# Re-timing the attention epilogue, the output-projection steps and the FFN chain, with separate scratch for the residual statistics

A Trainium2 kernel in raw Bass, reviewed for correctness before it was run.

## The reference

~~~python
import numpy as np
import jax
import jax.numpy as jnp
def _softmax(x, axis=-1):
    return jax.nn.softmax(x, axis=axis)
def _gelu(x):
    return jax.nn.gelu(x, approximate=True)
def _silu(x):
    return jax.nn.silu(x)
def _sigmoid(x):
    return jax.nn.sigmoid(x)
def _layernorm(x, axis=-1, eps=1e-05):
    m = jnp.mean(x, axis=axis, keepdims=True)
    v = jnp.var(x, axis=axis, keepdims=True)
    return (x - m) / jnp.sqrt(v + eps)
def _scatter_add(tgt, idx, src, axis=0):
    return tgt.at[idx].add(src)
def _segment_sum(src, seg, n):
    return jax.ops.segment_sum(src, seg, n)
kernel_name = 'mk_xattn_ffn_d1_seqx_r4_475a6a'
def setup_inputs(seed: int=0):
    np.random.seed(seed)
    _w = jnp.asarray
    def _rec_inputs():
        import jax
        import jax.numpy as jnp
        _rk = jax.random.key(seed)
        x = -0.000125 + 0.9999 * jax.random.normal(jax.random.fold_in(_rk, 1), (2, 512, 512), jnp.float32)
        _lenS = 512 - jax.random.randint(jax.random.fold_in(_rk, 7), (2,), 0, max(1, 512 // 4) + 1, jnp.int32)
        _lenS2 = 1024 - jax.random.randint(jax.random.fold_in(_rk, 8), (2,), 0, max(1, 1024 // 4) + 1, jnp.int32)
        _ctx_2048P = jax.random.normal(jax.random.fold_in(_rk, 11), (2, 16, 512), jnp.float32)
        _ctx_2048c = jax.random.dirichlet(jax.random.fold_in(_rk, 511), 0.3 * jnp.ones((16,), jnp.float32), (2, 1024))
        _ctx_2048t = jnp.einsum('bsk,bkd->bsd', _ctx_2048c, _ctx_2048P)
        _ctx_2048t = _ctx_2048t * jax.lax.rsqrt(jnp.mean(jnp.square(_ctx_2048t)) + 1e-12) * 0.953939
        ctx_2048 = 1.72703e-05 + 1.00003 * (_ctx_2048t + 0.3 * jax.random.normal(jax.random.fold_in(_rk, 611), (2, 1024, 512), jnp.float32))
        return (x, ctx_2048)
    x, ctx_2048 = _rec_inputs()
    def _L0_xattn_setup():
        import jax, jax.numpy as jnp
        import numpy as np
        DIM = 512
        NH = 16
        HD = DIM // NH
        EPS = 1e-06
        IMG_LEN = 257
        def rms_norm(x, w, eps=EPS):
            xf = x.astype(jnp.float32)
            y = xf * jax.lax.rsqrt(jnp.mean(xf * xf, axis=-1, keepdims=True) + eps)
            return y.astype(x.dtype) * w
        def linear(x, w, b):
            return jnp.einsum('blc,oc->blo', x, w) + b
        def attention(q, k, v):
            scale = 1.0 / jnp.sqrt(jnp.asarray(HD, q.dtype))
            scores = jnp.einsum('bqhd,bkhd->bhqk', q, k) * scale
            probs = jax.nn.softmax(scores, axis=-1)
            return jnp.einsum('bhqk,bkhd->bqhd', probs, v)
        key = jax.random.key(seed)
        ks = jax.random.split(key, 12)
        B, L = (2, 2048)
        s = 0.02
        inp = {'x': jax.random.normal(ks[0], (B, L, DIM), jnp.float32), 'context': jax.random.normal(ks[1], (B, 769, DIM), jnp.float32), 'q_w': jax.random.normal(ks[2], (DIM, DIM), jnp.float32) * s, 'q_b': jnp.zeros((DIM,), jnp.float32), 'k_w': jax.random.normal(ks[3], (DIM, DIM), jnp.float32) * s, 'k_b': jnp.zeros((DIM,), jnp.float32), 'v_w': jax.random.normal(ks[4], (DIM, DIM), jnp.float32) * s, 'v_b': jnp.zeros((DIM,), jnp.float32), 'k_img_w': jax.random.normal(ks[5], (DIM, DIM), jnp.float32) * s, 'k_img_b': jnp.zeros((DIM,), jnp.float32), 'v_img_w': jax.random.normal(ks[6], (DIM, DIM), jnp.float32) * s, 'v_img_b': jnp.zeros((DIM,), jnp.float32), 'o_w': jax.random.normal(ks[7], (DIM, DIM), jnp.float32) * s, 'o_b': jnp.zeros((DIM,), jnp.float32), 'norm_q_w': jnp.ones((DIM,), jnp.float32), 'norm_k_w': jnp.ones((DIM,), jnp.float32), 'norm_k_img_w': jnp.ones((DIM,), jnp.float32)}
        return inp
    _L0_xattn_all = _L0_xattn_setup()
    _L0_xattn_in = {k: v for k, v in _L0_xattn_all.items() if k in ('q_w', 'q_b', 'k_w', 'k_b', 'v_w', 'v_b', 'k_img_w', 'k_img_b', 'v_img_w', 'v_img_b', 'o_w', 'o_b', 'norm_q_w', 'norm_k_w', 'norm_k_img_w')}
    del _L0_xattn_all
    def _L0_ffn_setup():
        import jax, jax.numpy as jnp
        import numpy as np
        EPS = 1e-06
        K_STEPS = 4
        USE_GATING = True
        def layer_norm(x, gamma, beta):
            mu = jnp.mean(x, axis=-1, keepdims=True)
            var = jnp.mean(jnp.square(x - mu), axis=-1, keepdims=True)
            return (x - mu) * jax.lax.rsqrt(var + EPS) * gamma + beta
        key = jax.random.key(seed)
        B, L, D, H = (4, 1024, 512, 2048)
        ks = jax.random.split(key, 16)
        s = 0.02
        return {'x': jax.random.normal(ks[0], (B, L, D), dtype=jnp.float32), 'in_gamma': jnp.ones((D,), jnp.float32), 'in_beta': jnp.zeros((D,), jnp.float32), 'agg_w': jax.random.normal(ks[1], (D, D), jnp.float32) * s, 'agg_b': jnp.zeros((D,), jnp.float32), 'pn_gamma': jnp.ones((D,), jnp.float32), 'pn_beta': jnp.zeros((D,), jnp.float32), 'd1_w': jax.random.normal(ks[2], (D, H), jnp.float32) * s, 'd1_b': jnp.zeros((H,), jnp.float32), 'd2_w': jax.random.normal(ks[3], (H, D), jnp.float32) * s, 'd2_b': jnp.zeros((D,), jnp.float32), 'bc_w': jax.random.normal(ks[4], (D, D), jnp.float32) * s, 'bc_b': jnp.zeros((D,), jnp.float32), 'gate_w': jax.random.normal(ks[5], (D, D), jnp.float32) * s, 'gate_b': jnp.zeros((D,), jnp.float32), 'out_gamma': jnp.ones((D,), jnp.float32), 'out_beta': jnp.zeros((D,), jnp.float32)}
    _L0_ffn_all = _L0_ffn_setup()
    _L0_ffn_in = {k: v for k, v in _L0_ffn_all.items() if k in ('in_gamma', 'in_beta', 'agg_w', 'agg_b', 'pn_gamma', 'pn_beta', 'd1_w', 'd1_b', 'd2_w', 'd2_b', 'bc_w', 'bc_b', 'gate_w', 'gate_b', 'out_gamma', 'out_beta')}
    del _L0_ffn_all
    return {'x': x, 'ctx_2048': ctx_2048, 'L0_xattn_q_w': _L0_xattn_in['q_w'], 'L0_xattn_q_b': _L0_xattn_in['q_b'], 'L0_xattn_k_w': _L0_xattn_in['k_w'], 'L0_xattn_k_b': _L0_xattn_in['k_b'], 'L0_xattn_v_w': _L0_xattn_in['v_w'], 'L0_xattn_v_b': _L0_xattn_in['v_b'], 'L0_xattn_k_img_w': _L0_xattn_in['k_img_w'], 'L0_xattn_k_img_b': _L0_xattn_in['k_img_b'], 'L0_xattn_v_img_w': _L0_xattn_in['v_img_w'], 'L0_xattn_v_img_b': _L0_xattn_in['v_img_b'], 'L0_xattn_o_w': _L0_xattn_in['o_w'], 'L0_xattn_o_b': _L0_xattn_in['o_b'], 'L0_xattn_norm_q_w': _L0_xattn_in['norm_q_w'], 'L0_xattn_norm_k_w': _L0_xattn_in['norm_k_w'], 'L0_xattn_norm_k_img_w': _L0_xattn_in['norm_k_img_w'], 'L0_ffn_in_gamma': _L0_ffn_in['in_gamma'], 'L0_ffn_in_beta': _L0_ffn_in['in_beta'], 'L0_ffn_agg_w': _L0_ffn_in['agg_w'], 'L0_ffn_agg_b': _L0_ffn_in['agg_b'], 'L0_ffn_pn_gamma': _L0_ffn_in['pn_gamma'], 'L0_ffn_pn_beta': _L0_ffn_in['pn_beta'], 'L0_ffn_d1_w': _L0_ffn_in['d1_w'], 'L0_ffn_d1_b': _L0_ffn_in['d1_b'], 'L0_ffn_d2_w': _L0_ffn_in['d2_w'], 'L0_ffn_d2_b': _L0_ffn_in['d2_b'], 'L0_ffn_bc_w': _L0_ffn_in['bc_w'], 'L0_ffn_bc_b': _L0_ffn_in['bc_b'], 'L0_ffn_gate_w': _L0_ffn_in['gate_w'], 'L0_ffn_gate_b': _L0_ffn_in['gate_b'], 'L0_ffn_out_gamma': _L0_ffn_in['out_gamma'], 'L0_ffn_out_beta': _L0_ffn_in['out_beta']}
def reference(x, ctx_2048, L0_xattn_q_w, L0_xattn_q_b, L0_xattn_k_w, L0_xattn_k_b, L0_xattn_v_w, L0_xattn_v_b, L0_xattn_k_img_w, L0_xattn_k_img_b, L0_xattn_v_img_w, L0_xattn_v_img_b, L0_xattn_o_w, L0_xattn_o_b, L0_xattn_norm_q_w, L0_xattn_norm_k_w, L0_xattn_norm_k_img_w, L0_ffn_in_gamma, L0_ffn_in_beta, L0_ffn_agg_w, L0_ffn_agg_b, L0_ffn_pn_gamma, L0_ffn_pn_beta, L0_ffn_d1_w, L0_ffn_d1_b, L0_ffn_d2_w, L0_ffn_d2_b, L0_ffn_bc_w, L0_ffn_bc_b, L0_ffn_gate_w, L0_ffn_gate_b, L0_ffn_out_gamma, L0_ffn_out_beta):
    import jax
    import jax.numpy as jnp
    def _L0_xattn_ref(x, context, q_w, q_b, k_w, k_b, v_w, v_b, k_img_w, k_img_b, v_img_w, v_img_b, o_w, o_b, norm_q_w, norm_k_w, norm_k_img_w):
        import jax, jax.numpy as jnp
        import numpy as np
        DIM = 512
        NH = 16
        HD = DIM // NH
        EPS = 1e-06
        IMG_LEN = 257
        def rms_norm(x, w, eps=EPS):
            xf = x.astype(jnp.float32)
            y = xf * jax.lax.rsqrt(jnp.mean(xf * xf, axis=-1, keepdims=True) + eps)
            return y.astype(x.dtype) * w
        def linear(x, w, b):
            return jnp.einsum('blc,oc->blo', x, w) + b
        def attention(q, k, v):
            scale = 1.0 / jnp.sqrt(jnp.asarray(HD, q.dtype))
            scores = jnp.einsum('bqhd,bkhd->bhqk', q, k) * scale
            probs = jax.nn.softmax(scores, axis=-1)
            return jnp.einsum('bhqk,bkhd->bqhd', probs, v)
        B, L, _ = x.shape
        ctx_img = context[:, :IMG_LEN]
        ctx_txt = context[:, IMG_LEN:]
        q = rms_norm(linear(x, q_w, q_b), norm_q_w).reshape(B, L, NH, HD)
        k = rms_norm(linear(ctx_txt, k_w, k_b), norm_k_w).reshape(B, -1, NH, HD)
        v = linear(ctx_txt, v_w, v_b).reshape(B, -1, NH, HD)
        k_img = rms_norm(linear(ctx_img, k_img_w, k_img_b), norm_k_img_w).reshape(B, -1, NH, HD)
        v_img = linear(ctx_img, v_img_w, v_img_b).reshape(B, -1, NH, HD)
        img_x = attention(q, k_img, v_img)
        txt_x = attention(q, k, v)
        out = (txt_x + img_x).reshape(B, L, DIM)
        return linear(out, o_w, o_b)
    def _L0_ffn_ref(x, in_gamma, in_beta, agg_w, agg_b, pn_gamma, pn_beta, d1_w, d1_b, d2_w, d2_b, bc_w, bc_b, gate_w, gate_b, out_gamma, out_beta):
        import jax, jax.numpy as jnp
        import numpy as np
        EPS = 1e-06
        K_STEPS = 4
        USE_GATING = True
        def layer_norm(x, gamma, beta):
            mu = jnp.mean(x, axis=-1, keepdims=True)
            var = jnp.mean(jnp.square(x - mu), axis=-1, keepdims=True)
            return (x - mu) * jax.lax.rsqrt(var + EPS) * gamma + beta
        x_norm = layer_norm(x, in_gamma, in_beta)
        thought = x_norm[:, -1, :] @ agg_w + agg_b
        for _ in range(K_STEPS):
            t = layer_norm(thought, pn_gamma, pn_beta)
            t = jax.nn.gelu(t @ d1_w + d1_b, approximate=False)
            thought = thought + (t @ d2_w + d2_b)
        broadcast = (thought @ bc_w + bc_b)[:, None, :]
        if USE_GATING:
            gate = jax.nn.sigmoid(x @ gate_w + gate_b)
            out = x + gate * broadcast
        else:
            out = x + broadcast
        return layer_norm(out, out_gamma, out_beta)
    x = x + _L0_xattn_ref(_layernorm(x, axis=-1), ctx_2048, L0_xattn_q_w, L0_xattn_q_b, L0_xattn_k_w, L0_xattn_k_b, L0_xattn_v_w, L0_xattn_v_b, L0_xattn_k_img_w, L0_xattn_k_img_b, L0_xattn_v_img_w, L0_xattn_v_img_b, L0_xattn_o_w, L0_xattn_o_b, L0_xattn_norm_q_w, L0_xattn_norm_k_w, L0_xattn_norm_k_img_w)
    x = x + _L0_ffn_ref(_layernorm(x, axis=-1), L0_ffn_in_gamma, L0_ffn_in_beta, L0_ffn_agg_w, L0_ffn_agg_b, L0_ffn_pn_gamma, L0_ffn_pn_beta, L0_ffn_d1_w, L0_ffn_d1_b, L0_ffn_d2_w, L0_ffn_d2_b, L0_ffn_bc_w, L0_ffn_bc_b, L0_ffn_gate_w, L0_ffn_gate_b, L0_ffn_out_gamma, L0_ffn_out_beta)
    return x
_drawn_inputs = setup_inputs
def setup_inputs(seed=0):
    import zlib
    import numpy as np
    out = dict(_drawn_inputs(seed))
    spreads = {'L0_xattn_q_b': (0.0, 0.637),
     'L0_xattn_k_b': (0.0, 0.8),
     'L0_xattn_v_b': (0.0, 0.1),
     'L0_xattn_k_img_b': (0.0, 0.8),
     'L0_xattn_v_img_b': (0.0, 0.1),
     'L0_xattn_o_b': (0.0, 0.1),
     'L0_xattn_norm_q_w': (1.0, 0.6),
     'L0_xattn_norm_k_w': (1.0, 0.6),
     'L0_xattn_norm_k_img_w': (1.0, 0.6),
     'L0_ffn_in_gamma': (1.0, 0.6),
     'L0_ffn_in_beta': (0.0, 0.736),
     'L0_ffn_agg_b': (0.0, 0.355),
     'L0_ffn_pn_gamma': (1.0, 0.6),
     'L0_ffn_pn_beta': (0.0, 0.653),
     'L0_ffn_d1_b': (0.0, 0.324),
     'L0_ffn_d2_b': (0.0, 0.1),
     'L0_ffn_bc_b': (0.0, 0.336),
     'L0_ffn_gate_b': (0.0, 0.8),
     'L0_ffn_out_gamma': (1.0, 0.2),
     'L0_ffn_out_beta': (0.0, 0.1)}
    factors = {}
    for name, (base, spread) in spreads.items():
        noise = np.random.default_rng([zlib.crc32(name.encode()), seed]).standard_normal(out[name].shape)
        drawn = base * np.exp(spread * noise) if base else spread * noise
        out[name] = jnp.asarray(drawn.astype(out[name].dtype))
    for name, factor in factors.items():
        out[name] = (out[name] * factor).astype(out[name].dtype)
    return out
~~~

## The kernel before

This version passed the check below.

Parts that the change does not touch are left out, as marked.

~~~python
from contextlib import ExitStack
import numpy as np
import concourse.bass as bass
from concourse import mybir
F32 = mybir.dt.float32
F32R = mybir.dt.float32r
ALU = mybir.AluOpType
ACT = mybir.ActivationFunctionType
AX = mybir.AxisListType
P = 128
D = 512
KC = D // P
NB = 2
TOK = 512
KEYS = 1024
IMG = 257
IMG_CHUNK = IMG // P
NH = 16
HD = D // NH
HPG = P // HD
NG = NH // HPG
QH = TOK // 2
NU = 2 * NB * NG
CH = KEYS // P
PAIRS = 6
NP = 4
ORDER = (3, 4, 5, 6, 7, 2, 0, 1)
N_ADDED = 5
NX = 4
XS = 6
F_EVERY = 3
F_TAIL = 3
LEAD = 4
HID = 2048
K_STEPS = 4
CHUNKS = 2
EPS_LN = 1e-5
EPS = 1e-6
SCALE = 1.0 / float(np.sqrt(np.float32(HD)))
COLS = ['L0_xattn_q_b', 'L0_xattn_k_b', 'L0_xattn_k_img_b', 'L0_xattn_norm_q_w', 'L0_xattn_norm_k_w',
        'L0_xattn_norm_k_img_w', 'L0_xattn_v_b', 'L0_xattn_v_img_b', 'L0_ffn_in_gamma', 'L0_ffn_in_beta',
        'L0_ffn_pn_gamma', 'L0_ffn_pn_beta']
QB, KB, KIB, NQ, NK, NKI, VB, VIB, ING, INB, PNG, PNB = range(len(COLS))
ROWS = ['L0_xattn_o_b', 'L0_ffn_gate_b', 'L0_ffn_out_gamma', 'L0_ffn_out_beta']
R_O, R_GATE, R_OG, R_OB = range(4)
def make_plan():
    plan = []
    add = lambda *e: plan.append(e)
    def proj(tile, ocs=range(KC)):
        kind = TILES[tile]
        for oc in ocs:
            for piece in range(2 if kind[0] == 'k' and kind[2] == 0 else 1):
                add('proj', tile, oc, piece)
    def v(b, chunks):
# ... lines 55 to 117 left out
    add('norm', 3, 0)
    proj(4, (1,))
    split('c11a')
    split('c11b')
    proj(4, (2,))
    add('norm', 3, 1)
    proj(4, (3,))
    add('norm', 3, 2)
    add('norm', 3, 3)
    for oc in range(KC):
        proj(5, (oc,))
        if oc == 2:
            add('sumsq', 4)
        if oc == 3:
            add('norm', 4, 0)
        add('S1', oc)
    before = {0: (('norm', 4, 1), ('load_v', 0), ('load_v', 1)), 1: (('sumsq', 5), ('norm', 4, 2)), 2: (('norm', 4, 3), ('norm', 5, 0)),
              3: (('norm', 5, 1), ('norm', 5, 2)), 4: (('norm', 5, 3), ('load', 2))}
    for c in range(CH):
        v(1, (c,))
        for e in before.get(c, ()):
            add(*e)
        add('S1', KC + c)
        if c == 3:
            add('maxes', 0)
        if c == 4:
            add('shift', 0)
        if c == 5:
            add('spread', 0)
    add('phase2')
    ahead = 8 + LEAD
    extra, post = {}, {}
    def at(step, *e):
        extra.setdefault(step, []).append(e)
        if e[0] == 'ch_stat':
            post.setdefault(step, []).append(('ch_rstd', e[1]))
    def closed(s):
        while any((s + n + ahead) % 8 == 1 for n in range(1, KC // CHUNKS)):
            s += 1
        return s
    s = 8 * 8 + 5
    at(s, 'ch_row')
    at(s + 2, 'ch_stat', 0)
    at(s + 3, 'ch_ln', 0)
    at(s + 3, 'ch_stat', 1)
    at(s + 4, 'ch_ln', 1)
    at(s + 5, 'ch_turn', 0)
    at(s + 6, 'ch_agg')
    at(s + 6, 'ch_stat', 2)
    s += 7
    for k in range(K_STEPS):
        at(s, 'ch_ln', 2 + k)
        at(s + 1, 'ch_turn', 1 + k)
        s = closed(s + 2)
        for kc in range(KC):
            at(s + kc // CHUNKS, 'ch_d1', k, kc)
        s += KC // CHUNKS
        at(s, 'ch_gelu', k)
        at(s + 1, 'ch_hT', k)
        s = closed(s + 2)
        for m in range(KC):
            at(s + m // CHUNKS, 'ch_d2', k, m)
        s += KC // CHUNKS
        at(s, 'ch_sum', k)
        if k < K_STEPS - 1:
            at(s, 'ch_stat', 3 + k)
        s += 1
    at(s, 'ch_turn', 1 + K_STEPS)
    at(s + 1, 'ch_bc')
    at(s + 2, 'ch_spread', 0)
    at(s + 2, 'ch_spread', 1)
    s += 3
    at(s, 'res2')
    for f in range(8):
        if f >= 6:
            s = max(s, 8 * NU + 2)
        while (s + 4 + ahead) % 8 == 1 and s + 4 < 8 * NU:
            s += 1
        if f in (0, XS):
            at(s, 'f_terms', f // XS)
        for n, e in ((1, ('f_norm', f)), (2, ('f_turn', f)), (3, ('f_gate', f, 0)),
                     (4, ('f_gate', f, 1)),
                     (5, ('f_exp', f)), (6, ('f_sig', f)), (8, ('f_stat2', f)), (9, ('f_out', f))):
            older = extra.setdefault(s + n, [])
            older.insert(1 if e == ('f_gate', f, 1) and older[:1] == [('f_gate', f, 0)] else 0, e)
        s += F_EVERY if s < 8 * NU else F_TAIL
    cut = {s for s, es in extra.items() for e in es if e[0] in ('ch_d1', 'ch_d2', 'f_gate') and e[2] > 0
           and not any(x[:2] == e[:2] and x[2] == 0 for x in es)}
    for k in range(4):
        s = 8 * NG * (k + 1) + 2
        for n in range(2):
            while s in cut:
                s += 1
            extra.setdefault(s, []).insert(n if k == 3 else 0, ('o', k, n))
            s += 1 if k < 3 else 0
    last = max(max(extra), 8 * NU + 1)
    for r in range(last + 1):
        if r < 8 * NU:
            add('S2', r)
            if r % 8 == 0 and r > 0 and r // 8 + 2 < NU:
                add('load', r // 8 + 2)
            if r % 8 == 1 and r // 8 + 1 < NU and r > 8:
                add('load_v', r // 8 + 1)
        if 1 <= r <= 8 * NU:
            add('PV', r - 1)
            if r % 8 == 0:
                add('attn', r // 8 - 1)
        if r % 8 == 1 and 8 < r <= 8 * NU + 1:
            add('weigh', r // 8 - 1)
        t = r + ahead
        if t % 8 == 0 and t // 8 <= NU:
            add('maxes', t // 8 - 1)
        if r == 2:
            add('late', r)
        elif r % 8 == 7 and r // 8 < XS:
            add('bias', r // 8)
        elif r % 8 == 5 and r < 64:
            add('late', 3 + r // 8)
        for e in extra.get(r, []):
            plan.append(e)
        if t < 8 * NU:
            add('S1', t)
        if t % 8 == 0 and t <= 8 * NU:
            add('shift', t // 8 - 1)
        if t % 8 == 1 and 8 < t <= 8 * NU + 1:
            add('spread', t // 8 - 1)
        plan += post.get(r, [])
    return plan
TILES = [('k', 0, 1), ('k', 0, 0), ('q', 1), ('q', 0), ('k', 1, 0), ('k', 1, 1)]
TILE_TOKENS = (0, 1, 1, 0, 1, 0)
PIECES = [(n, kc) for kc in range(KC) for n in ('c01', 'wk')]
SPLITS = [n for n, kc in PIECES] + ['c00', 'wki', 'wvi', 'wv', 'wq', 'c10', 'c11a', 'c11b']
SPLIT_OF = {n: i for i, n in enumerate(SPLITS)}
JOBS = {'xT': 'dve', 'proj': 'act', 'sumsq': 'act', 'v': 'act', 'vimg': 'act', 'shift': 'dve', 'o': 'dve',
        'ch_turn': 'dve', 'ch_agg': 'dve', 'ch_d1': 'dve', 'ch_hT': 'dve', 'ch_d2': 'dve', 'ch_sum': 'dve',
        'ch_bc': 'dve', 'ch_spread': 'dve', 'f_turn': 'act', 'f_gate': 'dve'}
PV_BANK = 3
SUM_BANK = 6
SHARED_BANK = 7
def build(nc, T, out):
    plan = make_plan()
    jobs = [e for e in plan if e[0] in JOBS and not (e[0] in ('ch_d1', 'ch_d2') and e[2] < KC - 1)
            and not (e[0] == 'f_gate' and e[2] == 0)]
    for n, e in enumerate(plan):
        if e[0] in ('ch_d1', 'ch_d2', 'f_gate') and e[2] == 0:
            end = plan.index((e[0], e[1], 1 if e[0] == 'f_gate' else KC - 1))
            within = [x for x in plan[n:end] if x[0] in JOBS and x[:2] != e[:2]]
            assert not within, within
    job_at = {e: n for n, e in enumerate(jobs)}
    in_plan = {e: n for n, e in enumerate(plan)}
    last_v = job_at[('v', 1, CH - 1)]
    n_s1 = sum(in_plan[e] < in_plan[('S1', 0)] for e in jobs)
    bank_of = [n % 8 if n < n_s1 else SHARED_BANK if n > last_v or e[0] == 'shift' else 3 + (n - n_s1) % 4 for n, e in enumerate(jobs)]
    n_late = next(n for n, e in enumerate(jobs) if in_plan[e] > in_plan[('S1', 8 * NU - 1)] and e[0].startswith('f_'))
    for n in range(n_late, len(jobs)):
        bank_of[n] = (SHARED_BANK, 0, 1, 2)[(n - n_late) % 4]
# ... lines 274 to 285 left out
    def unit(u):
        k = u // NG
        return 1 - k // NB, k % NB, u % NG
    def pair_slot(u, j):
        n = 2 * u + j // 2
        return n % PAIRS, j % 2, n // PAIRS
    ctx = ExitStack()
    with ctx:
        base = (nc.sbuf_base + 63) // 64 * 64
        KB_ = 1024
# ... lines 296 to 315 left out
        mask = sb("mask", [P, 2], F32, o); o += 32
        bst = sb("bst", [P, 8, 6], F32, o); o += 192
        mv = sb("mv", [P, 8, 2], F32, o); o += 64
        rs = sb("rs", [P, 8], F32, o); o += 64
        cst = sb("cst", [P, 6], F32, o); o += 32
        cmv = sb("cmv", [P, 2], F32, o); o += 32
        crs = sb("crs", [P, 1], F32, o); o += 32
        fst = sb("fst", [P, 2, 6], F32, o); o += 64
        fmv = sb("fmv", [P, 2, 2], F32, o); o += 32
        frs = sb("frs", [P, 2], F32, o); o += 32
# ... lines 326 to 362 left out
        zt = sb("zt", [P, NX, D], F32, arena + 16 * KB_)
        attT = sb("attT", [P, NG, QH], F32, rest + 16 * KB_ + 512)
        bcb1 = sb("bcb1", [P, D], F32, rest + 20 * KB_ + 512)
        x2s = sb("x2s", [P, XS, D], F32, rest + 22 * KB_ + 512)
        def residual(f):
            return x2s[:, f, :] if f < XS else x2e[:, f - XS, :]
        psum = ctx.enter_context(nc.psum_tensor("psum", [P, 8, 512], F32))
        score2 = psum[:, 4:6, :].rearrange("p b n -> p (b n)")
        kscr = nc.dram_tensor("kscr", (2, NB, D, KEYS), F32).ap()
        iscr = nc.dram_tensor("iscr", (4 * HPG, HPG, KEYS), F32).ap()
        qscr = nc.dram_tensor("qscr", (2, 2, D, NB * QH), F32).ap()
        vscr = nc.dram_tensor("vscr", (NB, CH + 1, P, D), F32).ap()
        def sem(name):
            return ctx.enter_context(nc.semaphore(name))
# ... lines 377 to 431 left out
        f_rstd = sem("f_rstd")
        x2_stats = sem("x2_stats")
        x2_rstd = sem("x2_rstd")
        x2_terms = sem("x2_terms")
# ... lines 436 to 450 left out
        def last_job(test):
            return max(n for n, e in enumerate(jobs) if test(e))
        last_q = [last_job(lambda e: e[0] == 'proj' and e[1] == 3 - h) for h in range(2)]
        def split_parts(i):
            name = SPLITS[i]
# ... lines 456 to 472 left out
        def _(sp):
# ... lines 474 to 512 left out
            def load_k(u):
# ... lines 514 to 526 left out
                if u < 3:
                    sp.dma_start(kst[96:96 + 4 * HPG, pairs].rearrange("r p j n -> r (p j) n").bitcast(F32),
                                 iscr).then_inc(ind_placed[u], 16)
                if u == NG:
                    for s in range(2):
                        sp.wait_ge(hl_stored[s], stores_of(6))
# ... lines 533 to 553 left out
            def phase2():
# ... lines 555 to 561 left out
                for f in range(XS):
                    h, b, _ = unit(NG * (f // 2))
                    sp.dma_start(residual(f), T['x'][b, (2 * h + f % 2) * P:(2 * h + f % 2 + 1) * P, :]).then_inc(res_loaded, 16)
                sp.dma_start(wbuf[:], T['wo'].rearrange("(k p) n -> p k n", p=P)).then_inc(wo_loaded, 16)
            def load_v(u):
                h, b, g = unit(u)
                if u == 0:
                    for s in range(4):
                        sp.wait_ge(v_stored[s], v_stores(s, CH + 1))
                    sp.wait_ge(job_done, last_k + 1)
                if u == NG:
                    for s in range(4):
                        sp.wait_ge(v_stored[s], v_stores(s, 2 * (CH + 1)))
# ... lines 575 to 582 left out
            def f_out(f):
                h, b, _ = unit(NG * (f // 2))
                sp.wait_ge(out_ready, f + 1)
                sp.dma_start(out.rearrange("b (q p) d -> b q p d", p=P)[b, 2 * h + f % 2], residual(f))\
                  .then_inc(out_stored, 16)
            steps = {'norm': norm, 'vstore': vstore, 'load_k': load_k, 'load_q': load_q, 'load': load, 'load_v': load_v, 'phase2': phase2,
# ... lines 589 to 594 left out
        def _(pe):
            def open_bank(n):
                m = before_in_bank(bank_of[n], n)
                if n >= n_late and bank_of[n] != SHARED_BANK and m <= last_v:
                    pe.wait_ge(max_done, 16 * NU)
                elif m is not None:
                    eng, count = emptied(m)
# ... lines 602 to 612 left out
            def three_passes(ps, left, right):
                for kc in range(KC):
                    for a, b in ((0, 0), (0, 1), (1, 0)):
                        mm = pe.matmul(ps, left(a, kc), right(b, kc), start=(kc == 0 and a + b == 0), stop=(kc == KC - 1 and a == 1))
                return mm
            def k01(kc):
                pe.wait_ge(lo_done, 2 * kc + 2)
                for oc in range(KC):
                    job = job_at[('proj', 0, oc, 0)]
                    for a, b in ((0, 0), (0, 1), (1, 0)):
                        mm = pe.matmul(psum[:, bank_of[job], :], w_parts['wk'][:, a, kc, oc * P:(oc + 1) * P],
                                       token_parts[0][:, b, kc, :], start=(kc == 0 and a + b == 0), stop=(kc == KC - 1 and a == 1))
                    if kc == KC - 1:
                        mm.then_inc(job_done, 1)
            def proj(tile, oc, piece):
# ... lines 628 to 632 left out
                ps = open_bank(job)
                if oc == 0 and piece == 0:
                    if kind[0] == 'q':
                        pe.wait_ge(emptied_by['dve'], emptied(job_at[('xT', kind[1], 3)])[1])
# ... lines 637 to 678 left out
            def S2(r):
                u, c = r // 8, r % 8
                if r == 0:
                    bank_before_attention(4)
                    bank_before_attention(5)
                if c == 0 and u < 3:
                    pe.wait_ge(ind_placed[u], 16)
                if c == 0:
                    pe.wait_ge(shift_written, u + 1)
                k0 = ORDER[c] * P
                for j in range(HPG):
                    slot, jj, _ = pair_slot(u, j)
                    if r > 0 and j % 2 == 0:
                        pe.wait_ge(exp2_done, 2 * r - 1 + j // 2)
                    mm = pe.matmul(score2[:, j * QH:(j + 1) * QH], kst[0:96 + 4 * HPG, slot, jj, k0:k0 + P],
# ... lines 694 to 696 left out
            def PV(r):
                u, c = r // 8, r % 8
                if c == 0:
                    pe.wait_ge(v_loaded[u % 2], 16 * (u // 2 + 1))
                    if u == 0:
                        bank_before_attention(PV_BANK)
                        bank_before_attention(SUM_BANK)
                    else:
                        pe.wait_ge(pv_emptied, u)
# ... lines 706 to 711 left out
                def add_sum(kind, source, st, first, last):
                    for j in range(HPG):
                        mm = pe.matmul(psum[32 * j:32 * j + 32, SUM_BANK, st * QH:(st + 1) * QH], ones[:, kind, :],
                                       source[:, j * QH:(j + 1) * QH], start=first, stop=last)
                    return mm
# ... lines 717 to 727 left out
                mm.then_inc(pv_done, 1)
            def shift(u):
                ps = open_bank(job_at[('shift', u)])
                pe.wait_ge(negm_done, u + 1)
                for qt in range(2):
                    mm = pe.matmul(ps[96:96 + 4 * HPG, qt * P:(qt + 1) * P], negm[:, u % 2, qt], ident[:, :], start=True, stop=True)
                mm.then_inc(job_done, 1)
            def o(k, n):
                ps = open_bank(job_at[('o', k, n)])
                pe.wait_ge(attn_done, NG * (k + 1))
                if k == 0:
                    pe.wait_ge(wo_loaded, 16)
                elif n == 0 and k >= 2:
                    pe.wait_ge(w_loaded, 16 * (2 * k - 2))
                for g in range(NG):
                    mm = pe.matmul(ps, attT[:, g, n * P:(n + 1) * P], wbuf[:, g, :], start=(g == 0), stop=(g == NG - 1))
                mm.then_inc(job_done, 1)
            def ch_turn(i):
# ... lines 746 to 822 left out
            steps = {'k01': k01, 'xT': xT, 'proj': proj, 'sumsq': sumsq, 'v': v, 'vimg': vimg, 'S1': S1, 'S2': S2, 'PV': PV,
                     'shift': shift, 'o': o, 'ch_turn': ch_turn, 'ch_agg': ch_agg, 'ch_d1': ch_d1, 'ch_hT': ch_hT,
                     'ch_d2': ch_d2, 'ch_sum': ch_sum, 'ch_bc': ch_bc, 'ch_spread': ch_spread, 'f_turn': f_turn,
                     'f_gate': f_gate}
# ... lines 827 to 830 left out
        def _(act):
# ... lines 832 to 851 left out
            def xstat(h):
                act.wait_ge(x_mean, 2 - h)
                rstd(rs[:, 4 * h:4 * h + 4], mv[:, 4 * h:4 * h + 4, 1], epsln[:, 0:1]).then_inc(x_rstd, 1)
            def xT(h, n):
                job = job_at[('xT', h, n)]
# ... lines 857 to 860 left out
            def proj(tile, oc, piece):
                _, c0, _, k0, k1, bias, _ = pieces(tile)[piece]
                job = job_at[('proj', tile, oc, piece)]
                if piece == 0:
                    if tile >= 1:
                        act.wait_ge(sumsq_added, (KC - 1) * (tile - 1) + max(oc, 1))
                    elif oc == 0:
                        act.wait_ge(const_loaded, 16 * n_const)
                if tile >= 2 and piece == 0:
                    act.wait_ge(norm_done, KC * (tile - 2) + oc + 1)
                act.wait_ge(job_done, job + 1)
                src = psum[:, bank_of[job], k0 - c0:k1 - c0]
                b = colp[:, bias, oc:oc + 1]
                act.activation(raw4[:, tile % 2, oc, k0:k1], src, ACT.Identity, bias=b)
                act.activation(sq4[:, oc, k0:k1], src, ACT.Square, bias=b).then_inc(emptied_by['act'], 1)
            def sumsq(tile):
                job = job_at[('sumsq', tile)]
                if tile >= 2:
                    act.wait_ge(norm_done, KC * (tile - 1))
                act.wait_ge(job_done, job + 1)
                r = rt[:, tile % 2, :]
                n = emptied(job)[1]
                act.activation(r, psum[:, bank_of[job], :], ACT.Ln, bias=epsf[:, 0:1]).then_inc(emptied_by['act'], 1)
                act.wait_ge(emptied_by['act'], n)
                act.activation(r, r, ACT.Exp, scale=-0.5).then_inc(rms_done, 1)
            def fill_vbuf(i, job, scale):
                if i >= 4:
                    act.wait_ge(v_stored[i % 4], 16 * (i // 4))
                act.wait_ge(job_done, job + 1)
                act.activation(vbuf[:, i % 4, :], psum[:, bank_of[job], :], ACT.Copy, scale=scale).then_inc(emptied_by['act'], 1)
            def v(b, c):
                fill_vbuf((CH + 1) * b + c + (c >= IMG_CHUNK), job_at[('v', b, c)], mask[:, 1:2] if c == IMG_CHUNK else 1.0)
            def vimg(b):
                fill_vbuf((CH + 1) * b + IMG_CHUNK, job_at[('vimg', b)], mask[:, 0:1])
            def S2(r):
                if r >= NP:
                    u, c = (r - NP) // 8, (r - NP) % 8
                    act.wait_ge(pv_done, r - NP + 1 + (c == N_ADDED))
                    if c < N_ADDED:
                        act.wait_ge(added_done, (N_ADDED - 1) * u + max(c, 1))
                for n in range(2):
                    part = slice(512 * n, 512 * (n + 1))
                    act.wait_ge(s2_done, 2 * r + n + 1)
                    act.activation(prob[:, r % NP, part], score2[:, part], ACT.Exp).then_inc(exp2_done, 1)
            def attn(u):
                act.wait_ge(pv_done, 8 * (u + 1))
                if u > 0:
                    act.wait_ge(attn_done, u)
                act.copy(pvc[:].rearrange("p s n -> p (s n)"), psum[:, PV_BANK, :]).then_inc(pv_emptied, 1)
                sums = psum[:, SUM_BANK, :]
                act.activation(sums, sums, ACT.Ln).then_inc(sum_logged, 1)
                act.wait_ge(sum_logged, u + 1)
                act.activation(sums, sums, ACT.Exp, scale=-1.0).then_inc(rsum_done, 1)
            def shift(u):
                job = job_at[('shift', u)]
                act.wait_ge(job_done, job + 1)
                rows_of = slice(96, 96 + 4 * HPG)
                act.copy(crow[rows_of, 0, :], psum[rows_of, bank_of[job], 0:QH]).then_inc(shift_high, 1)
            def spread(u):
                slot = pair_slot(u, 0)[0]
                rows_of = slice(96, 96 + 4 * HPG)
                act.wait_ge(shift_low, u + 1)
                act.copy(qst[rows_of, slot:slot + 2].rearrange("p a b n -> p (a b) n"),
                         crow[rows_of, 1, :].rearrange("p (o n) -> p o n", o=1).to_broadcast([4 * HPG, 4, QH])).then_inc(shift_written, 1)
            def ch_rstd_of(i):
                act.wait_ge(ch_stats, i + 1)
                rstd(crs[0:32, :], cmv[0:32, 1:2], (epsln if i == 0 else epsf)[0:32, 0:1]).then_inc(ch_rstd, 1)
            def ch_gelu(k):
                act.wait_ge(gelu_in, k + 1)
                act.activation(hb[:, :], hb[:, :], ACT.Gelu).then_inc(gelu_done, 1)
                act.preload_act_table_set("natural_log_exp_and_others")
            def f_terms(i):
                tiles = slice(0, XS) if i == 0 else slice(XS, 8)
                act.wait_ge(x2_stats, tiles.stop)
                rstd(xterms[:, 0, tiles], mv[:, tiles, 1], epsln[:, 0:1]).then_inc(x2_rstd, 1)
            def f_norm(f):
                act.wait_ge(x2_terms, 1 + f // XS)
                if f >= NX:
                    act.wait_ge(mix_done, f - NX + 1)
                act.activation(x2n[:, f % NX, :], residual(f), ACT.Identity, bias=xterms[:, 1, f:f + 1], scale=xterms[:, 0, f:f + 1])\
                   .then_inc(x2n_done, 1)
            def f_turn(f):
                job = job_at[('f_turn', f)]
                act.wait_ge(job_done, job + 1)
                act.copy(xTt[:, f % 2].rearrange("p k n -> p (k n)"), psum[:, bank_of[job], :]).then_inc(emptied_by['act'], 1)
            def f_exp(f):
                z = zt[:, f % NX, :]
                act.wait_ge(z_ready, f + 1)
                act.activation(z, z, ACT.Exp, scale=-1.0).then_inc(z_exp, 1)
            def f_sig(f):
                z = zt[:, f % NX, :]
                act.wait_ge(z_exp, f + 1)
                link(act.activation(z, z, ACT.Ln, bias=1.0))
                act.activation(z, z, ACT.Exp, scale=-1.0).then_inc(gate_done, 1)
            def f_stat2(f):
                act.wait_ge(f_stats, f + 1)
                rstd(frs[:, f % 2:f % 2 + 1], fmv[:, f % 2, 1:2], epsf[:, 0:1]).then_inc(f_rstd, 1)
            act.preload_act_table_set("natural_log_exp_and_others")
            act.wait_ge(ones_ready, 1)
            steps = {'late_ctx': late_ctx, 'split': split, 'xstat': xstat, 'xT': xT, 'proj': proj, 'sumsq': sumsq, 'v': v, 'vimg': vimg, 'attn': attn,
                     'S2': S2, 'ch_rstd': ch_rstd_of, 'ch_gelu': ch_gelu, 'f_terms': f_terms, 'f_norm': f_norm, 'f_turn': f_turn,
                     'f_exp': f_exp, 'f_sig': f_sig, 'f_stat2': f_stat2,
                     'shift': shift, 'spread': spread}
            for e in plan:
                if e[0] in steps:
                    steps[e[0]](*e[1:])
        @block.vector
        def _(dve):
            links = [0]
            def link(ins):
                links[0] += 1
                ins.then_inc(dve_order, 1)
                dve.wait_ge(dve_order, links[0])
            dve.memset(epsln[:, :], EPS_LN)
            dve.memset(negt[:], 3e38)
            dve.memset(mask[:, 0:1], 0.0)
            dve.memset(mask[:, 1:2], 1.0)
            dve.memset(ones[:, 0, :], 1.0)
            dve.memset(ones[:, 1, :], 0.0)
            link(dve.memset(ones[:, 2, :], 1.0))
            dve.memset(mask[0:1, 0:1], 1.0)
            dve.memset(mask[0:1, 1:2], 0.0)
            dve.memset(ones[0:1, 1, :], 1.0)
            link(dve.memset(ones[0:1, 2, :], 0.0))
            dve.memset(epsf[:, :], EPS)
            dve.memset(inv_d[:, :], 1.0 / D).then_inc(ones_ready, 1)
            def consts():
                dve.wait_ge(const_loaded, 16 * n_const)
                dve.tensor_scalar(qw[:, :], colp[:, NQ, :], SCALE, None, ALU.mult)
                dve.tensor_tensor(vbias[:, :], colp[:, VB, :], colp[:, VIB, :], ALU.add).then_inc(qw_ready, 1)
            def stats(src, st, mean_var):
                link(dve.bn_stats(st, src))
                return dve.bn_aggr(mean_var, st)
            def split(i):
                src, hi, lo, _ = split_parts(i)
                dve.wait_ge(hi_done, i + 1)
                dve.tensor_tensor(lo, src, hi, ALU.subtract).then_inc(lo_done, 1)
            def xstat(h):
                dve.wait_ge(x_loaded[h], 32)
                for n in range(4):
                    dve.bn_stats(bst[:, 4 * h + n, :], xin[:, 4 * h + n, :]).then_inc(dve_order, 1)
                links[0] += 4
                dve.wait_ge(dve_order, links[0])
                for n in range(4):
                    ins = dve.bn_aggr(mv[:, 4 * h + n, :], bst[:, 4 * h + n, :])
                ins.then_inc(x_mean, 1)
            def xnorm(h):
                dve.wait_ge(x_mean, 2 - h)
                dve.wait_ge(x_rstd, 2 - h)
                for n in range(4):
                    i = 4 * h + n
                    dve.tensor_scalar(xin[:, i, :], xin[:, i, :], mv[:, i, 0:1], rs[:, i:i + 1], ALU.subtract, ALU.mult)\
                       .then_inc(xn_done, 1)
            def xT(h, n):
# ... lines 1015 to 1040 left out
                    if half == 0:
                        dve.tensor_reduce(negt[:, u % 2, qt, 0, j:j + 1], psum[:, n % 3, 0:IMG], AX.X, ALU.max, negate=True)
                    k0 = IMG if half == 0 else 0
                    dve.tensor_reduce(negt[:, u % 2, qt, half, HPG + j:HPG + j + 1], psum[:, n % 3, k0:512], AX.X, ALU.max, negate=True)\
                       .then_inc(max_done, 1)
            def maxes(u):
                dve.wait_ge(max_done, 16 * (u + 1))
                for qt in range(2):
                    twice = negt[:, u % 2, qt].rearrange("p (o s) j -> p o j s", o=1).to_broadcast([P, 2, 2 * HPG, 2])
                    ins = dve.tensor_reduce(negm[:, u % 2, qt].rearrange("p (o j) -> p o j", o=2), twice, AX.X, ALU.min)
                ins.then_inc(negm_done, 1)
            def weigh(u):
                g = u % NG
                dve.wait_ge(rsum_done, u + 1)
                if u >= NG and g == 0:
                    dve.wait_ge(job_done, job_at[('o', u // NG - 1, 1)] + 1)
                dve.wait_ge(pv_emptied, u + 1)
                first, second = psum[:, SUM_BANK, 0:QH], psum[:, SUM_BANK, QH:2 * QH]
                dve.tensor_tensor(first, pvc[:, 0, :], first, ALU.mult).then_inc(attn_mult, 1)
                dve.tensor_tensor(pvc[:, 1, :], pvc[:, 1, :], second, ALU.mult).then_inc(attn_mult, 1)
                dve.wait_ge(attn_mult, 2 * (u + 1))
                dve.scalar_tensor_tensor(attT[:, g, :], first, vbias[:, g:g + 1], pvc[:, 1, :], ALU.add, ALU.add)\
                   .then_inc(attn_done, 1)
            def shift(u):
                job = job_at[('shift', u)]
                if u > 0:
                    dve.wait_ge(shift_written, u)
                dve.wait_ge(shift_high, u + 1)
                rows_of = slice(96, 96 + 4 * HPG)
                dve.scalar_tensor_tensor(crow[rows_of, 1, :], crow[rows_of, 0, :], lows[rows_of, 0:1],
                                         psum[rows_of, bank_of[job], 0:QH], ALU.mult, ALU.add).then_inc(emptied_by['dve'], 1)
                dve.wait_ge(emptied_by['dve'], emptied(job)[1])
                dve.engine_nop().then_inc(shift_low, 1)
            def o(k, n):
                job = job_at[('o', k, n)]
                f = 2 * k + n
                dve.wait_ge(res_ready, f + 1)
                dve.wait_ge(job_done, job + 1)
                dve.tensor_tensor(residual(f), psum[:, bank_of[job], :], residual(f), ALU.add).then_inc(emptied_by['dve'], 1)
                dve.wait_ge(emptied_by['dve'], emptied(job)[1])
                stats(residual(f), fst[:, f % 2, :], mv[:, f, :]).then_inc(x2_stats, 1)
            def ch_stat(i):
                src = chx if i < 2 else th
                if i == 0:
                    dve.wait_ge(row_loaded, 32)
                elif i == 1:
                    dve.wait_ge(ch_norm, 1)
                else:
                    job = job_at[('ch_agg',)] if i == 2 else job_at[('ch_sum', i - 3)]
                    dve.wait_ge(emptied_by['dve'], emptied(job)[1])
                stats(src[:, :], cst[0:32, :], cmv[0:32, :]).then_inc(ch_stats, 1)
            def ch_ln(i):
                src = chx if i < 2 else th
                dve.wait_ge(ch_stats, i + 1)
                dve.wait_ge(ch_rstd, i + 1)
                dve.tensor_scalar(chx[:, :], src[:, :], cmv[0:32, 0:1], crs[0:32, 0:1], ALU.subtract, ALU.mult).then_inc(ch_norm, 1)
            def ch_turn(i):
                job = job_at[('ch_turn', i)]
                dve.wait_ge(job_done, job + 1)
                for kc in range(KC):
                    src = psum[:, bank_of[job], kc * 32:(kc + 1) * 32]
                    if i == 1 + K_STEPS:
                        ins = dve.tensor_copy(tT[:, kc, :], src)
                    else:
                        ga, be = (ING, INB) if i == 0 else (PNG, PNB)
                        ins = dve.tensor_scalar(tT[:, kc, :], src, colp[:, ga, kc:kc + 1], colp[:, be, kc:kc + 1], ALU.mult, ALU.add)
                ins.then_inc(emptied_by['dve'], 1)
            def gather(dst, bank, row):
                for j in range(4):
                    cols = slice(j * P, (j + 1) * P)
                    ins = dve.tensor_tensor(dst[:, cols], psum[32 * j:32 * j + 32, bank, 0:P], chrow[row:row + 32, cols], ALU.add)
                ins.then_inc(emptied_by['dve'], 1)
            def ch_agg():
                job = job_at[('ch_agg',)]
                dve.wait_ge(job_done, job + 1)
                gather(th, bank_of[job], 32)
            def ch_d1(k, kc):
                if kc < KC - 1:
                    return
                job = job_at[('ch_d1', k, KC - 1)]
                dve.wait_ge(job_done, job + 1)
# ... lines 1122 to 1147 left out
            def f_terms(i):
                tiles = slice(0, XS) if i == 0 else slice(XS, 8)
                dve.wait_ge(x2_rstd, i + 1)
                dve.scalar_tensor_tensor(xterms[:, 1, tiles], mv[:, tiles, 0], -1.0, xterms[:, 0, tiles], ALU.mult, ALU.mult).then_inc(x2_terms, 1)
            def f_gate(f, half):
                if half == 0:
# ... lines 1154 to 1162 left out
            def f_stat2(f):
                dve.wait_ge(mix_done, f + 1)
                stats(zt[:, f % NX, :], fst[:, f % 2, :], fmv[:, f % 2, :]).then_inc(f_stats, 1)
            def f_out(f):
                z = zt[:, f % NX, :]
# ... lines 1168 to 1170 left out
                link(dve.tensor_tensor(z, z, rows[:, R_OG, :], ALU.mult))
                dve.tensor_tensor(residual(f), z, residual(f), ALU.add).then_inc(out_ready, 1)
            steps = {'consts': consts, 'split': split, 'xstat': xstat, 'xnorm': xnorm, 'xT': xT, 'norm': norm, 'S1': S1, 'maxes': maxes, 'weigh': weigh,
                     'shift': shift, 'o': o, 'ch_stat': ch_stat, 'ch_ln': ch_ln, 'ch_turn': ch_turn, 'ch_agg': ch_agg,
                     'ch_d1': ch_d1, 'ch_hT': ch_hT, 'ch_d2': ch_d2, 'ch_sum': ch_sum, 'ch_bc': ch_bc,
                     'ch_spread': ch_spread, 'f_terms': f_terms, 'f_gate': f_gate,
# ... lines 1177 to 1181 left out
        def _(pool):
# ... lines 1183 to 1190 left out
            def sumsq(tile):
                for oc in range(1, KC):
                    pool.wait_ge(emptied_by['act'], emptied(job_at[('proj', tile, oc, len(pieces(tile)) - 1)])[1])
                    if oc == 1 and tile >= 1:
                        pool.wait_ge(job_done, job_at[('sumsq', tile - 1)] + 1)
                    first = sq4[:, 0, :] if oc == 1 else ssum[:, :]
# ... lines 1197 to 1199 left out
            def load_res(f):
                h, b, _ = unit(NG * (f // 2))
                pool.dma_start(residual(f), T['x'][b, (2 * h + f % 2) * P:(2 * h + f % 2 + 1) * P, :]).then_inc(res2_loaded, 16)
            def add_o_bias(f):
                pool.tensor_tensor(residual(f), residual(f), rows[:, R_O, :], ALU.add).then_inc(res_ready, 1)
            def ch_hT(k):
                if k == K_STEPS - 1:
# ... lines 1207 to 1264 left out
            def f_norm(f):
                pool.wait_ge(x2n_done, f + 1)
                pool.tensor_tensor(residual(f), residual(f), rows[:, R_OB, :], ALU.add).then_inc(x2b_ready, 1)
            def f_sig(f):
                h, b, _ = unit(NG * (f // 2))
                z = zt[:, f % NX, :]
                pool.wait_ge(gate_done, f + 1)
# ... lines 1272 to 1280 left out
def kernel(**inputs):
# ... lines 1282 to 1292 left out
    host = {
# ... lines 1294 to 1303 left out
        'ident': eye, 'ind': ind, 'lows': lows, 'sel': np.tile(eye[:32, :32], (4, 1)),
# ... lines 1305 to 1307 left out
    T = {n: nc.dram_tensor(n, a.shape, F32, kind="ExternalInput").ap() for n, a in arrays.items()}
    out = nc.dram_tensor("out", (NB, TOK, D), F32, kind="ExternalOutput").ap()
# ... lines 1310 to 1313 left out
~~~

## The change

The softmax denominator's logarithm and exponential leave the `attn` step and become `attn_log` and `attn_exp`, each one plan step later, so ScalarE no longer does a burst of epilogue work at every unit boundary. `weigh` on VectorE follows two steps later than before, and the output projection and the FFN chain move back by two steps to stay behind it. The last unit keeps the compact form because nothing is left to overlap with. The per-tile statistics after the output projection now use the `bst` slots left over from the first layer norm, so they no longer share `fst` with the final norm.

~~~diff
--- before.py
+++ after.py
@@ -154,9 +154,9 @@
     def closed(s):
         while any((s + n + ahead) % 8 == 1 for n in range(1, KC // CHUNKS)):
             s += 1
         return s
-    s = 8 * 8 + 5
+    s = 8 * 8 + 7
     at(s, 'ch_row')
     at(s + 2, 'ch_stat', 0)
     at(s + 3, 'ch_ln', 0)
     at(s + 3, 'ch_stat', 1)
@@ -203,9 +203,9 @@
         s += F_EVERY if s < 8 * NU else F_TAIL
     cut = {s for s, es in extra.items() for e in es if e[0] in ('ch_d1', 'ch_d2', 'f_gate') and e[2] > 0
            and not any(x[:2] == e[:2] and x[2] == 0 for x in es)}
     for k in range(4):
-        s = 8 * NG * (k + 1) + 2
+        s = 8 * NG * (k + 1) + (4 if k < 3 else 2)
         for n in range(2):
             while s in cut:
                 s += 1
             extra.setdefault(s, []).insert(n if k == 3 else 0, ('o', k, n))
@@ -221,10 +221,16 @@
         if 1 <= r <= 8 * NU:
             add('PV', r - 1)
             if r % 8 == 0:
                 add('attn', r // 8 - 1)
-        if r % 8 == 1 and 8 < r <= 8 * NU + 1:
-            add('weigh', r // 8 - 1)
+        u = r // 8 - 1
+        if 0 <= u < NU:
+            if r % 8 == (1 if u < NU - 1 else 0):
+                add('attn_log', u)
+            if r % 8 == (2 if u < NU - 1 else 0):
+                add('attn_exp', u)
+            if r % 8 == (3 if u < NU - 1 else 1):
+                add('weigh', u)
         t = r + ahead
         if t % 8 == 0 and t // 8 <= NU:
             add('maxes', t // 8 - 1)
         if r == 2:
@@ -906,10 +912,13 @@
                 act.wait_ge(pv_done, 8 * (u + 1))
                 if u > 0:
                     act.wait_ge(attn_done, u)
                 act.copy(pvc[:].rearrange("p s n -> p (s n)"), psum[:, PV_BANK, :]).then_inc(pv_emptied, 1)
+            def attn_log(u):
                 sums = psum[:, SUM_BANK, :]
                 act.activation(sums, sums, ACT.Ln).then_inc(sum_logged, 1)
+            def attn_exp(u):
+                sums = psum[:, SUM_BANK, :]
                 act.wait_ge(sum_logged, u + 1)
                 act.activation(sums, sums, ACT.Exp, scale=-1.0).then_inc(rsum_done, 1)
             def shift(u):
                 job = job_at[('shift', u)]
@@ -959,9 +968,9 @@
             act.wait_ge(ones_ready, 1)
             steps = {'late_ctx': late_ctx, 'split': split, 'xstat': xstat, 'xT': xT, 'proj': proj, 'sumsq': sumsq, 'v': v, 'vimg': vimg, 'attn': attn,
                      'S2': S2, 'ch_rstd': ch_rstd_of, 'ch_gelu': ch_gelu, 'f_terms': f_terms, 'f_norm': f_norm, 'f_turn': f_turn,
                      'f_exp': f_exp, 'f_sig': f_sig, 'f_stat2': f_stat2,
-                     'shift': shift, 'spread': spread}
+                     'shift': shift, 'spread': spread, 'attn_log': attn_log, 'attn_exp': attn_exp}
             for e in plan:
                 if e[0] in steps:
                     steps[e[0]](*e[1:])
         @block.vector
@@ -1077,9 +1086,9 @@
                 dve.wait_ge(res_ready, f + 1)
                 dve.wait_ge(job_done, job + 1)
                 dve.tensor_tensor(residual(f), psum[:, bank_of[job], :], residual(f), ALU.add).then_inc(emptied_by['dve'], 1)
                 dve.wait_ge(emptied_by['dve'], emptied(job)[1])
-                stats(residual(f), fst[:, f % 2, :], mv[:, f, :]).then_inc(x2_stats, 1)
+                stats(residual(f), bst[:, f, :], mv[:, f, :]).then_inc(x2_stats, 1)
             def ch_stat(i):
                 src = chx if i < 2 else th
                 if i == 0:
                     dve.wait_ge(row_loaded, 32)
~~~

## The check

The check is the build for the chip, then a run in the instruction-level simulator with its race detector on. The run must end, and the outputs must be finite and agree with the reference within bounds. The ways it can end:

A. it passes
B. a data race: two accesses to the same memory (SBUF, PSUM or DRAM) that nothing orders, a PSUM bank conflict among them
C. a semaphore race: a wait that different increments can meet, or an increment or clear that is not ordered with a wait and can change what the wait sees
D. deadlock or hang: instructions wait on each other for ever, whether the build finds the cycle, the simulator stops, or the run times out
E. NaN or inf turns up in an output or on the way
F. wrong values: finite, but they differ from the reference by more than the check allows
G. a read of memory that was never written or still holds another tile's data, or an access out of bounds
H. the build refuses the kernel: no space, an operand or instruction that the hardware rules do not allow, or a check of the builder such as low-precision accumulation
I. the chip stops the program with an error

## The review, before the run

**SUM_BANK (bank 6), the riskiest buffer.** PE writes it in `add_sum`. ACT rewrites it in `attn_log` and `attn_exp`, and DVE reads and overwrites it in `weigh`. Its lifetime is now two steps longer.
- PE to ACT: `attn(u)` waits `pv_done, 8 * (u + 1)`, and `attn_log(u)` follows it on ACT.
- Ln to Exp: `act.wait_ge(sum_logged, u + 1)` moved along with the Exp.
- Exp to DVE: `weigh` waits `rsum_done, u + 1`.
- DVE back to PE: this wait lies in lines that are not shown. Chunks 0..4 are summed outside PE (`N_ADDED = 5`), so the first sum of unit u+1 should come at c >= 5. `PV(8(u+1)+5)` stands at plan step 8(u+1)+6, and `weigh(u)` is at 8(u+1)+3, so three steps remain. A wait on `attn_done` at c = 0 or 1 would now close a cycle, but nothing visible suggests one. `pv_emptied` is the c = 0 gate, and its increment is still the first thing `attn` does.

**PV_BANK and pvc.** The copy still waits `attn_done, u`. `weigh(u-1)` is at 8u+3 and `attn(u)` at 8u+8. Safe.

**Plan arithmetic.** For u < 15 the log, exp and weigh fall at 8(u+1)+1, +2 and +3. For u = 15, `attn`, log and exp are all at 128 in that order, and weigh is at 129. `last` is at least 129, so each event is emitted exactly once per unit. The ACT `steps` table has both new names.

**Output projection.** `o(k)` waits `attn_done, NG * (k + 1)`.
- k=0 is at 36 and 37, after weigh(3) at 35.
- k=1 is at 68 and 69, after weigh(7) at 67.
- k=2 wants 100, which is in `cut`, so it takes 101 and 102.
- k=3 stays at 130, after weigh(15) at 129.
- attT reuse: weigh(4), weigh(8) and weigh(12) at 43, 75 and 107 wait for o(·,1) at 37, 69 and 102.

**Shared bank 7.** Step 36 now holds o(0,0) and then `shift`. DVE order is maxes, o, S1, shift. PE order is o, S1, shift. `open_bank` for the shift waits on o's drain, which DVE reaches first. o(0,1) at 37 waits for the shift's drain, which needs only ACT's step 36. No cycle.

**Chain.** It starts at 71.
- d1 pairs: 80/81, 90/91, 99/100, 109/110.
- d2 pairs: 85/86, 94/95, 103/104, 113/114.
- No pair starts at a step equal to 4 mod 8, so no `shift` falls inside one. No `o` falls inside one either, so the `within` assertion holds.
- The wbuf order o(1), ch_agg, o(2), ch_bc, o(3) is 69, 77, 102, 117, 130. o(2) still sits beside ch_gelu(2) and ch_hT(2), as before.

**Final tiles.** They start at s = 119, 122, 125, 128, ..., which is the old pattern delayed by one tile.
- Gate pairs 122/123, 125/126, 128/129 and 131/132 are unbroken, and o(3) at 130 sits between pairs.
- S1(127) is at 115 and shift(15) at 116, both before the first late job, f_turn(0) at 121.
- f_terms(0) at 119 follows o(2,1). f_terms(1) at 137 follows o(3,1).

**bst.** It is [P,8,6], and f runs 0..7, so each use has its own slot. Its earlier reader is `xstat` on the same engine, long finished and passed by DVE's `x_mean` wait in `xnorm`. `link` orders bn_stats before bn_aggr. With `fst`, o(3,1) and f_stat2(1), both at step 130, would have used slot 1 in succession; that is gone.

**Numerics and ACT tables.** The arithmetic is unchanged. `ch_gelu` preloads the log/exp set again before any later Ln or Exp.

**Least trusted:** PE's unseen wait before `add_sum`. Even without an explicit one, DVE's later max increments feed PE's S1. At the end, f_gate(0) on DVE at 123, f_exp(0) on ACT at 124 and the following `exp2_done` order weigh(14) before PV at 126.

A 0.86, B 0.04, C 0.01, D 0.05, E 0.01, F 0.01, G 0.01, H 0.01, I 0.00.
Forecast: A.

## The result

The version passed the check.

## An earlier try

An earlier version of this change failed with a data race:

~~~text
RaceCondition: Single-core race (core 0)
WRITE(fst_73) without proper synchronization with prior op READ(fst_73) which is DVE instruction #747, but this WRITE is only synchronized with DVE instructions through #746.
Prior Instruction I-6737 : DVE BNStatsAggregate wait:S[dve_order]>=75 out=[dt.float32@mv_68_set+14:[[16, 128], [1, 2]]] in=[dt.float32@fst_73_set+6:[[12, 128], [1, 6]]]  update:S[x2_stats]++1
Current Instruction I-6739 : DVE BNStats wait:S[mix_done]>=2 out=[dt.float32@fst_73_set+6:[[12, 128], [1, 6]]] in=[dt.float32@zt_118_set+512:[[2048, 128], [1, 512]]]  update:S[dve_order]++1
~~~

From that version to this one:

~~~diff
--- before.py
+++ after.py
@@ -1081,19 +1081,19 @@
                 dve.wait_ge(emptied_by['dve'], emptied(job)[1])
                 dve.engine_nop().then_inc(shift_low, 1)
             def o(k, n):
                 job = job_at[('o', k, n)]
                 f = 2 * k + n
                 dve.wait_ge(res_ready, f + 1)
                 dve.wait_ge(job_done, job + 1)
                 dve.tensor_tensor(residual(f), psum[:, bank_of[job], :], residual(f), ALU.add).then_inc(emptied_by['dve'], 1)
                 dve.wait_ge(emptied_by['dve'], emptied(job)[1])
-                stats(residual(f), fst[:, f % 2, :], mv[:, f, :]).then_inc(x2_stats, 1)
+                stats(residual(f), bst[:, f, :], mv[:, f, :]).then_inc(x2_stats, 1)
             def ch_stat(i):
                 src = chx if i < 2 else th
                 if i == 0:
                     dve.wait_ge(row_loaded, 32)
                 elif i == 1:
                     dve.wait_ge(ch_norm, 1)
                 else:
                     job = job_at[('ch_agg',)] if i == 2 else job_at[('ch_sum', i - 3)]
                     dve.wait_ge(emptied_by['dve'], emptied(job)[1])
~~~

## Which parts matter

Each of these was run through the same check:

- the change without its part at lines 158 to 158 (from `s = 8 * 8 + 5`) of the kernel before: passed the check
- the change without its part at lines 1081 to 1081 (from `stats(residual(f), fst[:, f % 2, :], mv[:, f, :]).then_inc(x2_stats, 1`) of the kernel before: failed with a data race ("RaceCondition: Single-core race (core 0) / WRITE(fst_73) without proper synchronization with prior op READ(fst_73) which is DVE instruction #747, but this WRITE is only synchronized with DVE instructions through #746. / Prior Instruction I-6737 : DVE BNStatsAggregate wait:S[dve_order]>=75 out=[dt.float32@mv_68_set+14:[[16, 128], [1, 2]]] in=[dt.float32@fst_73_set+6:[[12, 128], [1, 6]]]  update:S[x2_stats]++1")

## Why

**Statistics scratch.** This is the place the runs decide. `stats` waits, through `link`, for its `bn_stats`, but its closing `bn_aggr` carries no wait on the same engine. The next VectorE write to that scratch slot must therefore be separated from the aggregate by some other wait.

- The move to `s = 8 * 8 + 7` shifts the chain. Counting through `closed`, the final tiles start at 119, 122, 125 and 128; with `8 * 8 + 5` they start at 116, 119, 122 and 125.
- `f_stat2(f)` comes eight steps after its tile starts, so `f_stat2(1)` is now at step 130. `o(3, 0)` and `o(3, 1)` are inserted at the head of step 130.
- `o(3, 1)` has f = 7. With `fst[:, f % 2, :]` it uses slot 1, and so does `f_stat2(1)`. No other VectorE work lies between them.
- `f_stat2` first waits on `mix_done`, which says nothing about VectorE's own aggregate.

The tool text shows exactly this pair. The aggregate into `mv_68_set+14` is f = 7. The following write to `fst_73_set+6` reads `zt_118_set+512`, which is f = 1. VectorE was known complete only through #746, one instruction short of the aggregate, #747.

The `bst` edit removes the sharing. `bst` is `[P, 8, 6]` and f runs from 0 to 7, so each residual tile has its own slot. The previous readers of those slots are the aggregates in `xstat`, and `xnorm` waits on VectorE with `dve.wait_ge(x_mean, 2 - h)`. Among themselves, `f_stat2(f)` and `f_stat2(f + 2)` still share an `fst` slot, but `f_out(f)` lies between them in the plan and its `link` waits for VectorE.

The kernel before used `fst` and passed. There the neighbour at step 130 was `f_stat2(2)`, on slot 0. The last slot-0 read before it was the aggregate of `o(3, 0)`, which the waits inside `o(3, 1)` cover. Slot parity kept that version clean. With the change, leaving out the chain shift passes and leaving out the `bst` edit fails. Using `fst` with the new epilogue but the old chain start was not run.

**Bank 6.**
- `attn(u)` waits `pv_done` to `8 * (u + 1)` before ScalarE reaches `attn_log`.
- `attn_exp` keeps `act.wait_ge(sum_logged, u + 1)`.
- `weigh` waits `rsum_done, u + 1`.
- The next unit's ScalarE epilogue waits `attn_done` in `attn`.

PE's own wait before it refills the bank is among the lines left out. The passing run shows that the simulator's race detector found nothing there.

**Each new step occurs once per unit.** For u < 15 the log, exp and weigh fall at offsets 1, 2 and 3 after the boundary. For u = 15, `attn`, `attn_log` and `attn_exp` stand in that order at step 128 and `weigh` at 129. Both new names are in ScalarE's `steps` table; a missing name would have been skipped silently by `if e[0] in steps`.

**Output projection.** `o(0, 0)` is at step 36 and `weigh(3)` at 35. With the old `+ 2`, VectorE's `o(0, 0)` at step 34 would precede `weigh(3)` in its own stream. It would wait on `job_done` from PE's `o(0, 0)`, which waits `attn_done` at 4, a count only `weigh(3)` completes. That would be a deadlock; it was not run.

**What the evidence does not settle.** The epilogue split and the projection delay were not run separately. The shift of the chain is not needed to pass. No timing is shown.

## On a chip

The simulator pass covers ordering and agreement with the reference, and nothing shown gives a run on a chip or any timing. The PSUM skill page says overlapping accesses by two engines to one bank and quadrant raise an error status and mostly give wrong reads or dropped writes, so the longer ScalarE and VectorE use of bank 6 rests on the semaphores in the code. The ScalarE page measures errors of up to 165 ULP for `exp` on the chip.

## The review in hindsight

The forecast was right. The step that decided it was the sentence "With `fst`, o(3,1) and f_stat2(1), both at step 130, would have used slot 1 in succession; that is gone." It rested on counting the final tiles to 119, 122, 125 and 128. The earlier try and the run without that edit both failed on exactly that pair.

The step arithmetic for the chain, the projections and the last unit also holds against the printed plan.

The closing paragraph is incomplete rather than wrong. After naming PE's unseen wait before `add_sum`, it gives two indirect orders: "Even without an explicit one, DVE's later max increments feed PE's S1." while S1 still runs, and f_gate(0), f_exp(0) and `exp2_done` for weigh(14) at the end. Both lean on waits in lines that are left out, which the review does not say. The passing run does not contradict them.

The review also did not explain why the same `fst` sharing was harmless before: the neighbour at step 130 then used the other slot.

## What to carry to other kernels

When a hand-written schedule is shifted, recompute which uses of each small rotating buffer become neighbours: a `% 2` slot can be clean only because the neighbouring index has the other parity. On one engine, program order did not satisfy the race detector here; a write after a read in the immediately preceding instruction needed a wait covering that read, or a buffer of its own. An edit that looks unrelated, such as a scratch tile swap, may be what makes a timing shift legal, so examine the two together.
